# Cross-attention block followed by a top-two mixture-of-experts feed-forward layer

A Trainium2 kernel in Tile, and a series of changes to it. Each change is traced through the code, then its result is given.

The outer loop walks eight groups of 512 tokens: `queries`, `probabilities`, `attend` and `project` run on the tensor, vector, scalar and GpSimd engines, with the steps of group `g - 1` mixed into those of group `g`. Routed rows go to a DRAM table, and `run_slots` then takes them expert by expert: token and weight loads run ahead, `transposed` turns the rows, a hidden layer with Silu fills `hT`, and `combine` of the preceding slot follows. With the eight experts of the test `NA` is 9; slots `NA` to `NA + 10` are wide, and their hidden layer uses `first_sums` and `hidden_by_quarters`, a scheme of seven products per block pair whose `f0` loop has more than one step. Tiles rotate through tags with few slots (`ps1` four, `ps2` two, `hidden` two, `nT` three), while `kept` tiles are fixed buffers reused for tokens, outputs and `sx`. Tile orders accesses by data dependence and slots, and `pinned` additionally calls `tc.keep_in_program_order` on an instruction.

## The inputs

The reference program's inputs, by name, type and shape:

~~~text
x: float32 [4, 1024, 256]
ctx_1024: float32 [4, 64, 256]
g_xattn: float32 [1]
g_ffn: float32 [1]
L0_xattn_w_qs: float32 [16, 256, 64]
L0_xattn_w_ks: float32 [16, 256, 64]
L0_xattn_w_vs: float32 [16, 256, 64]
L0_xattn_w_proj: float32 [256, 1024]
L0_xattn_b_proj: float32 [256]
L0_ffn_gate_w: float32 [8, 256]
L0_ffn_w1: float32 [8, 256, 1024]
L0_ffn_w2: float32 [8, 1024, 256]
~~~

## The kernel

This version passes the check below. Parts that the changes do not touch are left out, as marked.

~~~python
from contextlib import ExitStack, nullcontext
import concourse.bass as bass
import concourse.tile as tile
from concourse import mybir
from concourse._compat import with_exitstack
from concourse.masks import make_identity
F32 = mybir.dt.float32
I32 = mybir.dt.int32
AF = mybir.ActivationFunctionType
ALU = mybir.AluOpType
AX = mybir.AxisListType
PSUM = bass.MemoryType.PSUM
P = 128
EPS = 1e-5
NOWHERE = 1 << 20
@with_exitstack
def kernel_body(
    ctx: ExitStack,
    tc: tile.TileContext,
    x: bass.AP,
    context: bass.AP,
    g_xattn: bass.AP,
# ... lines 23 to 32 left out
):
    nc = tc.nc
    B, L, D = x.shape
    M = context.shape[1]
    H, _, DK = w_qs.shape
    E, _, F = w1.shape
    assert (D, M, DK, H % 2, F % P) == (256, 64, 64, 0, 0)
    T = 4
    G = T * P
    NG = B * L // G
    GB = L // G
    NP = H // 2
    NC = D // P
    NF = F // P
    N = B * L
    S = 2 * P
    NS = (2 * N + E * (S - 1)) // S
    SPARE = NS - 2 * N // S
    HG = NG // 2
    NA = -(-(2 * HG * G - E * (S - 1)) // S)
    NB = NS - NA
    SIXES, FIVES = 6, 5
    NW = SIXES + FIVES
    OFTEN, RARELY = 20, 22
    HALF = P // 2
    SPAN = N + 6 * HALF
    BEHIND = 12 * S
    Q = 32
    RW = D + 8
    const = ctx.enter_context(tc.tile_pool(name="const", bufs=1))
    blocks = ctx.enter_context(tc.tile_pool(name="blocks", bufs=1))
    shares = {"group": 8, "weight": 7, "hidden": 2}
    soft = ctx.enter_context(tc.tile_pool(name="soft", bufs=2))
    npool = ctx.enter_context(tc.tile_pool(name="n", bufs=3))
    rows = ctx.enter_context(tc.tile_pool(name="rows", bufs=2))
    work = ctx.enter_context(tc.tile_pool(name="work", bufs=3))
    routed = ctx.enter_context(tc.tile_pool(name="routed", bufs=6))
    small = ctx.enter_context(tc.tile_pool(name="small", bufs=3))
    ps2 = ctx.enter_context(tc.tile_pool(name="ps2", bufs=2, space=PSUM))
    ps1 = ctx.enter_context(tc.tile_pool(name="ps1", bufs=4, space=PSUM))
    def block(shape, name, share):
        return blocks.tile(shape, F32, tag=share, bufs=shares[share], name=name)
    def bank(name, spare=False):
        if spare:
            return ps2.tile([P, 2, 512], F32, tag="ps2", name=name)[:, 0]
        return ps1.tile([P, 512], F32, tag="ps1", name=name)
    xf = x.rearrange("b l d -> (b l) d").rearrange("(g t p) d -> g p t d", p=P, t=T)
    of = out.rearrange("b l d -> (b l) d").rearrange("(g t p) d -> g p t d", p=P, t=T)
    ctx_sb = soft.tile([P, NC, D], F32, tag="pr", name="ctx_sb")
# ... lines 82 to 84 left out
    dram = ctx.enter_context(tc.tile_pool(name="dram", bufs=1, space=bass.MemoryType.DRAM))
    table_rows = E * SPAN + BEHIND
    table = dram.tile([table_rows, RW], F32, tag="table", name="table")
    outf = out.rearrange("b l d -> (b l) d")
    kept = [const.tile([P, T * RW], F32, tag=f"x{g}", name=f"x{g}") for g in range(NG)]
# ... lines 90 to 93 left out
    def later(load):
        for first in first_loads:
            tc.add_manual_dep(
                load.ins,
                first.ins.name,
                mybir.DependencyInfo(mybir.DependencyClass.Sync, mybir.DependencyReason.DATA),
                reason="in turn",
            )
        return load
    def load_heads(w, name, queues, share, heads_of):
        t = block([P, NC, H, DK], name, share)
        def load(heads):
            return [
                later(
                    queue.dma_start(
                        t[:, c, heads], w[heads, c * P : (c + 1) * P, :].rearrange("h p k -> p h k")
                    )
                )
                for c, queue in enumerate(queues)
            ]
# ... lines 114 to 129 left out
    bias = const.tile([P, D], F32, tag="bias", name="bias")
    nc.sync.dma_start(bias, b_proj.partition_broadcast(P))
    tg = const.tile([P, 2], F32, tag="tg", name="tg")
    nc.sync.dma_start(tg[:, 0:1], g_xattn.partition_broadcast(P))
    nc.sync.dma_start(tg[:, 1:2], g_ffn.partition_broadcast(P))
    W = P // T
    gw = const.tile([P, NC, W], F32, tag="gw", name="gw")
# ... lines 137 to 145 left out
    ident = const.tile([P, P], F32, tag="ident", name="ident")
# ... lines 147 to 149 left out
    eps = const.tile([P, 1], F32, tag="eps", name="eps")
    nc.vector.memset(eps, EPS)
    power = const.tile([P, 1], F32, tag="power", name="power")
    nc.vector.memset(power, -0.5)
    before = const.tile([P, E, E], F32, tag="before", name="before")
# ... lines 155 to 157 left out
    earlier = const.tile([P, P], F32, tag="earlier", name="earlier")
# ... lines 159 to 162 left out
    ones = const.tile([P, P], F32, tag="ones", name="ones")
    nc.gpsimd.memset(ones, 1.0)
    start_row = const.tile([P, E], F32, tag="start_row", name="start_row")
    nc.gpsimd.iota(start_row, pattern=[[SPAN, E]], base=0, channel_multiplier=0, allow_small_or_imprecise_dtypes=True)
    token = const.tile([P, N // P], I32, tag="token", name="token")
    nc.gpsimd.iota(token, pattern=[[P, N // P]], base=0, channel_multiplier=1)
    edge = const.tile([1, N // HALF + 1], F32, tag="edge", name="edge")
    nc.gpsimd.iota(edge, pattern=[[HALF, N // HALF + 1]], base=0, channel_multiplier=0, allow_small_or_imprecise_dtypes=True)
    slot_no = const.tile([1, NB], F32, tag="slot_no", name="slot_no")
    nc.gpsimd.iota(slot_no, pattern=[[1, NB]], base=0, channel_multiplier=0, allow_small_or_imprecise_dtypes=True)
    next_expert = const.tile([1, 3 * E], F32, tag="next_expert", name="next_expert")
# ... lines 174 to 176 left out
    second_half = const.tile([P, 1], I32, tag="second_half", name="second_half")
    nc.gpsimd.memset(second_half, 0)
    nc.gpsimd.memset(second_half[HALF:], 1)
    taken = const.tile([P, E], F32, tag="taken", name="taken")
# ... lines 181 to 186 left out
    empty = const.tile([P, RW], F32, tag="empty", name="empty")
# ... lines 188 to 191 left out
    def apart(tensor, dma, part=None, behind=()):
        writers = [writer for name in behind for writer in written[name]]
        tc.declare_no_dep(dma.ins, group=tensor, keep=writers, reason="different rows")
        tc.add_to_no_dep_group(tensor, dma.ins)
        for writer in writers:
            tc.add_manual_dep(
                dma.ins,
                writer.name,
                mybir.DependencyInfo(mybir.DependencyClass.Sync, mybir.DependencyReason.DATA),
                reason="rows of the part",
            )
        if part:
            written.setdefault(part, []).append(dma.ins)
    def clear(i, n):
        r = table_rows // P // n
        apart(
            "table",
            nc.sync.dma_start(
                table.rearrange("(i p r) w -> i p r w", p=P, r=r)[i],
                empty.unsqueeze(1).to_broadcast([P, r, RW]),
            ),
            "cleared",
        )
    def pinned(instruction, pin=True):
        if pin:
            tc.keep_in_program_order(instruction)
    def ln_stats(groups, name):
        n = len(groups) * T
        mv = small.tile([P, n, 2], F32, tag="mv", name=f"mv_{name}")
        for i in range(n):
            st = small.tile([P, 6], F32, tag="st", name=f"st_{name}_{i}")
# ... lines 223 to 225 left out
        rstd = small.tile([P, n, 1], F32, tag="rstd", name=f"rstd_{name}")
# ... lines 227 to 233 left out
    def ln_norm(g, stats, name):
        mv, rstd = stats[g]
        nT[g] = npool.tile([P, NC, G], F32, tag="nT", name=f"nT_{name}_{g}")
# ... lines 237 to 240 left out
        elif first:
            keep = npool.tile([P, T, D], F32, tag="nT", name=f"keep_{name}_{g}")
        pt = [bank(f"pt_{name}_{g}_{c}", first) for c in range(NC)]
        for t in range(T):
            xn = keep[:, t, :] if keep is not None else work.tile([P, D], F32, tag="xn", name=f"xn_{name}_{g}_{t}")
# ... lines 246 to 258 left out
    def add_bias(g):
        nc.gpsimd.tensor_tensor(
            xg[g], xg[g], bias.unsqueeze(1).to_broadcast([P, T, D]), ALU.add
        )
    def transposed_context():
# ... lines 264 to 272 left out
        ctxT = npool.tile([P, NC, B * M], F32, tag="nT", name="ctxT")
# ... lines 274 to 290 left out
    def place_keys(p0, pk):
        pkv = pk.rearrange("p i (b m) -> p b i m", m=M)
        for j in range(2):
            rows = slice(j * DK, (j + 1) * DK)
            for h, to in enumerate(keys_of):
                to = to[rows, :, p0 : p0 + 2, j * M : (j + 1) * M]
                of = pkv[rows, h * B // 2 : (h + 1) * B // 2]
                copy = nc.vector.tensor_copy if j else nc.scalar.copy
                pinned(copy(to, of))
    def values(ctxT):
        n = 512 // P
        for b0 in range(0, B, 2):
            for p0 in range(0, NP, n):
# ... lines 304 to 321 left out
                yield
    def halves(name, share="group"):
        return [block([P, NP // 2, G], f"{name}_{i}", share) for i in range(2)]
    def of_pair(t, p):
        return t[p // (NP // 2)][:, p % (NP // 2), :]
    def queries(g, qT, pairs):
        for p in pairs:
            pq = bank(f"pq_{g}_{p}")
            for c in range(NC):
                product = nc.tensor.matmul(
                    pq,
                    wq[:, c, p * P : (p + 1) * P],
                    nT[g][:, c, :],
                    start=(c == 0),
                    stop=(c == NC - 1),
                )
                pinned(product, (g, p, c) == (0, 0, 0))
            nc.scalar.copy(of_pair(qT, p), pq)
    newest = []
    def probabilities(g, t, qT):
        sc = ps2.tile([P, NP // 2, 2, 2, M], F32, tag="ps2", name=f"sc_{g}_{t}")
# ... lines 343 to 351 left out
        mx = small.tile([P, H], F32, tag="mx", name=f"mx_{g}_{t}")
        nc.vector.tensor_reduce(mx, scv, AX.X, ALU.max)
        pr = soft.tile([P, H, M], F32, tag="pr", name=f"pr_{g}_{t}")
# ... lines 355 to 358 left out
        sm = small.tile([P, H], F32, tag="sm", name=f"sm_{g}_{t}")
# ... lines 360 to 365 left out
        return pr
    def transpose_probabilities(g, t, pr, aT):
        prv = pr.rearrange("p (i j) m -> p i (j m)", j=2)
        n = 512 // P
        for p0 in range(0, NP, n):
            pt = bank(f"pa_{g}_{t}_{p0}")
            for i in range(n):
                nc.tensor.transpose(pt[:, i * P : (i + 1) * P], prv[:, p0 + i, :], ident)
            nc.scalar.copy(
                aT[p0 // n][:, :, t * P : (t + 1) * P], pt.rearrange("p (i q) -> p i q", i=n)
            )
    def attend(g, pairs, qT, aT):
        for q in range(pairs[0] // 2, pairs[-1] // 2 + 1):
            po = [bank(f"po_{g}_{2 * q + j}") for j in range(2)]
            for r in range(2):
                for j in range(2):
                    half = slice(j * M, (j + 1) * M)
                    i = q * 2 + r
                    nc.tensor.matmul(
                        po[j][r * DK : (r + 1) * DK],
                        vs[half, g // GB, i, :],
                        of_pair(aT, i)[half],
                        start=True,
                        stop=True,
                    )
            for j in range(2):
                own = of_pair(qT, 2 * q + j)
                nc.vector.tensor_tensor(own, po[j], own, ALU.mult)
    def project(g, qT, t0):
        pp = bank(f"pp_{g}_{t0}").rearrange("p (t d) -> p t d", d=D)
        for i in range(2):
            t = t0 + i
            for p in range(NP):
                nc.tensor.matmul(
                    pp[:, i, :],
                    of_pair(qT, p)[:, t * P : (t + 1) * P],
                    wp[:, p, :],
                    start=(p == 0),
                    stop=(p == NP - 1),
                )
        nc.vector.scalar_tensor_tensor(
            xg[g][:, t0 : t0 + 2, :], pp, tg[:, 0:1], xg[g][:, t0 : t0 + 2, :], ALU.mult, ALU.add
        )
    R = GB * T
    def scores_of(shape, name):
        return small.tile([P] + shape, F32, tag=name.split("_")[0], bufs=1, name=name)
    def logits(g, lg):
# ... lines 413 to 422 left out
        lT = work.tile([P, D], F32, tag="xn", name=f"lT_{g}")[:, :P]
# ... lines 424 to 430 left out
    def route(lg, name):
        cmp = soft.tile([P, 2, R, E, E], F32, tag="pr", name=f"cmp_{name}")
# ... lines 433 to 462 left out
    def place(groups, routing, name):
# ... lines 464 to 474 left out
        of_choice = soft.tile([P, 2, 2, R, E], F32, tag="pr", name=f"of_choice_{name}")
# ... lines 476 to 478 left out
        found = small.tile([P, 2, 2, R], F32, tag="found", bufs=1, name=f"found_{name}")
        nc.vector.tensor_reduce(found, of_choice, AX.X, ALU.add)
        to_row = routed.tile([P, 2, R], I32, tag="to_row", bufs=B, name=f"to_row_{name}")
# ... lines 482 to 486 left out
    def weigh(groups, places):
        _, found = places
        for i, g in enumerate(groups):
            for k in range(2):
                w = (D + 3, 0)[k]
                nc.vector.tensor_copy(
                    wider_rows[g][:, :, w : w + 1], found[:, k, 1, i * T : (i + 1) * T].unsqueeze(2)
                )
# ... lines 495 to 509 left out
    def counts(name):
        pn = bank(f"pn_{name}")[:, :E]
        nc.tensor.matmul(pn, ones, taken, start=True, stop=True)
        count = const.tile([1, E], F32, tag=f"count_{name}", name=f"count_{name}")
        nc.vector.tensor_copy(count, pn[0:1, :])
        return count
    def edges_past(count, step, n, op, name, lowest=0):
        e = count.shape[1]
        full = soft.tile([1, e, n], F32, tag="pr", name=f"full_{name}")
        nc.vector.tensor_tensor(
            full,
            count.unsqueeze(2).to_broadcast([1, e, n]),
            edge[:, lowest : lowest + (n - 1) * step + 1 : step].unsqueeze(1).to_broadcast([1, e, n]),
            op,
        )
        past = const.tile([1, e], F32, tag=f"past_{name}", name=f"past_{name}")
        nc.vector.tensor_reduce(past, full, AX.X, ALU.add)
        return past
    def sum_before(slots, name):
        terms = soft.tile([1, E, E], F32, tag="pr", name=f"terms_{name}")
        nc.vector.tensor_tensor(
            terms, before[0:1], slots.unsqueeze(1).to_broadcast([1, E, E]), ALU.mult
        )
        total = const.tile([1, E], F32, tag=f"total_{name}", name=f"total_{name}")
        nc.vector.tensor_reduce(total, terms, AX.X, ALU.add)
        return total
    def vector(shape, name):
        return const.tile([1] + shape, F32, tag=name, name=name)
    def units_past(of, end, name):
        n, e = of.shape[1], end.shape[1]
        past = soft.tile([1, n, e], F32, tag="pr", name=f"behind_{name}")
        nc.vector.tensor_tensor(
            past,
            of.unsqueeze(2).to_broadcast([1, n, e]),
            end.unsqueeze(1).to_broadcast([1, n, e]),
            ALU.is_ge,
        )
        return past
    def sum_of_past(past, steps, out, name):
        n, e = past.shape[1:]
        terms = soft.tile([1, n, e], F32, tag="pr", name=f"steps_{name}")
        nc.vector.tensor_tensor(terms, past, steps.unsqueeze(1).to_broadcast([1, n, e]), ALU.mult)
        nc.vector.tensor_reduce(out, terms, AX.X, ALU.add)
    def early_table():
# ... lines 554 to 556 left out
        left = sum_before(slots, "a")
        nc.vector.tensor_scalar(left, left, -1.0, float(NA), ALU.mult, ALU.add)
        nc.vector.tensor_scalar(left, left, 0.0, None, ALU.max)
        nc.vector.tensor_tensor(slots, slots, left, ALU.min)
# ... lines 561 to 563 left out
        nc.vector.tensor_scalar(skip, slots, -float(S), float(SPAN), ALU.mult, ALU.add)
        past = units_past(slot_no[:, :NA], end, "a")
        where = vector([2, NA], "where_a")
        nc.vector.tensor_reduce(where[:, 0], past, AX.X, ALU.add)
        nc.vector.tensor_scalar(where[:, 0], where[:, 0], float(E - 1), None, ALU.min)
        sum_of_past(past, skip, where[:, 1], "skip_a")
        nc.vector.scalar_tensor_tensor(
            where[:, 1], slot_no[:, :NA], float(S), where[:, 1], ALU.mult, ALU.add
        )
        table = const.tile([1, 2, NA], I32, tag="table_a", name="table_a")
        nc.vector.tensor_copy(table, where)
        return table, slots
    def late_table(done):
        count = counts("b")
        v = nc.vector
        def total(of, name):
            out = vector([1], name)
            v.tensor_reduce(out, of, AX.X, ALU.add)
            return out
        def granted(wanted, limit, name):
            given = sum_before(wanted, name)
            v.tensor_scalar(given, given, -1.0, limit, ALU.mult, ALU.add)
            v.scalar_tensor_tensor(given, given, 0.0, wanted, ALU.max, ALU.min)
            return given
# ... lines 588 to 664 left out
        in_use = const.tile([1, 1], I32, tag="in_use", name="in_use")
# ... lines 666 to 689 left out
        table = const.tile([1, 3, NB], I32, tag="table_b", name="table_b")
        nc.vector.tensor_copy(table, where)
        return table, in_use
    flat = [t[:, : T * D].rearrange("p (t d) -> p t d", d=D) for t in kept]
    inputs = [flat[g][:, i : i + 2] for i in (0, 2) for g in range(HG - 1)], flat[HG:] + flat[2:HG]
    def places(s):
        late, at = (0, s) if s < NA else (1, s - NA)
        return inputs[late][at % len(inputs[late])][:, : 3 if is_wide(s) else 2]
    issued = []
    def tokens_of(s):
        return HG * G if s < NA else N
    def is_wide(s):
        return NA <= s < NA + NW
    def is_half(s):
        return NA + SIXES <= s < NA + NW
    def number(s, row, top):
        of, i = (tables[0], s) if s < NA else (tables[1], s - NA)
        _, values = nc.values_load_multi_w_load_instructions(
            of[0:1, row, i : i + 1],
            engines=[mybir.EngineType.SP],
            min_val=0,
            max_val=top,
            bass_reorder=False,
        )
        return values[0]
    def behind_loads():
        return tc.issue_after(issued[-1]) if issued else nullcontext()
    def load_tokens(s):
        blocks = 3 if is_wide(s) else 2
        ids = routed.tile([P, 3, 2, 2], F32, tag="ids", name=f"ids_{s}")[:, :blocks]
        xin = places(s)
        parts = [(1, 0, 2), (2, 2, 3)][: blocks - 1]
        behind = ["cleared", "table0"] if s < NA else ["cleared", "table0", "table1"]
        assert entered >= (HG if s < NA else NG) * T * 2
        inq = xin.rearrange("p t (i w) -> p (t i) w", w=D // 4)
        for row, first, last in parts:
            n = HALF if row == 2 and is_half(s) else (last - first) * P
            with behind_loads():
                r = number(s, row, table_rows - n)
            of = table[bass.ds(r, n), :]
            for k, w in enumerate((0, D + 2)):
                for p in range(0, P, min(n, P)):
                    rows_of = slice(p, p + min(n, P))
                    with tc.issue_after(load.ins) if k or p else nullcontext():
                        load = nc.sync.dma_start(
                            ids[rows_of, first:last, k],
                            of[:, w : w + 2].rearrange("(t p) c -> p t c", p=min(n, P)),
                        )
                    apart("table", load, behind=behind)
            for c in range(P // Q):
                with tc.issue_after(load.ins):
                    load = nc.sync.dma_start(
                        inq[c * Q : (c + 1) * Q, first * 4 : first * 4 + n // Q],
                        of[:, 2 + c * (D // 4) : 2 + (c + 1) * (D // 4)].rearrange("(i j) w -> j i w", j=Q),
                    )
# ... lines 745 to 747 left out
    def load_weights(s):
        with behind_loads():
            e = number(s, 0, E - 1)
        w = s - NA
        share = "weight" if s < NA or w % 2 == 0 else "group"
        a = block([P, NC, F], f"w1_{s}", share)
        nc.sync.dma_start(a, w1[bass.ds(e, 1)].rearrange("o (p c) f -> p (o c) f", p=P))
        b = block([P, NF, D], f"w2_{s}", share)
        issued[:] = [
            nc.sync.dma_start(b, w2[bass.ds(e, 1)].rearrange("o (c p) d -> p (o c) d", p=P)).ins
        ]
        return a, b
    def behind_softmax():
        return tc.issue_after(newest[0]) if newest else nullcontext()
    def behind_sums():
        return tc.issue_after(newest[1]) if newest else nullcontext()
    def transposed(s, xin):
        blocks = xin.shape[1]
        n = S + HALF if is_half(s) else blocks * P
        pool, tag = (rows, "xT") if blocks == 2 else (npool, "nT")
        xT = pool.tile([P, NC, n], F32, tag=tag, name=f"xT_{s}")
        turn = nc.vector.transpose(
            xT.rearrange("p c (i j) -> p i c j", j=Q),
            xin.rearrange("p t (i m c) -> p (t i) c m", c=NC, m=Q)[:, : n // Q],
        )
        pinned(turn, in_order)
        return xT
    def hidden(s, a, xT):
        n = xT.shape[2]
        if is_wide(s):
            share = "hidden" if (s - NA) % 2 == 0 else "group"
            hT = [block([P, NF // 2, n], f"hT_{s}_{i}", share) for i in range(2)]
        else:
            hT = [block([P, NF, n], f"hT_{s}", "hidden")]
        per_tile = NF // len(hT)
        step = 4 if attention_ends and not is_wide(s) else 2
        for f0 in range(0, NF, step):
            if not attention_ends:
                ph = bank(f"ph_{s}_{f0}").rearrange("p (i n) -> p i n", i=2)
            elif is_wide(s):
                ph = ps2.tile([P, 2, 512], F32, tag="ps2", name=f"ph_{s}_{f0}")[:, :, :n]
            else:
                ph = ps2.tile([P, step, n], F32, tag="ps2", name=f"ph_{s}_{f0}")
            for i in range(step):
                f = f0 + i
                for c in range(NC):
                    nc.tensor.matmul(
                        ph[:, i, :],
                        a[:, c, f * P : (f + 1) * P],
                        xT[:, c, :],
                        start=(c == 0),
                        stop=(c == NC - 1),
                    )
            f1 = f0 % per_tile
            nc.scalar.activation(hT[f0 // per_tile][:, f1 : f1 + step, :], ph, AF.Silu)
            yield hT
    attention_ends = in_order = False
    def first_sums(s, a, xT):
        half = NF // 2 * P
        sa = block([P, 4, half], f"sa_{s}", "weight")
        w = [[a[:, c, f * half : (f + 1) * half] for c in range(NC)] for f in range(2)]
        h = xT.shape[2] // 2
        sx = kept[(s + 1) % 2][:, : 4 * h].rearrange("p (q n) -> p q n", n=h)
        x = [[xT[:, c, t * h : (t + 1) * h] for t in range(2)] for c in range(NC)]
        for out_, in0, in1, op in (
            (sa[:, 0], w[1][0], w[1][1], ALU.add),
            (sa[:, 1], sa[:, 0], w[0][0], ALU.subtract),
            (sx[:, 0], x[0][1], x[0][0], ALU.subtract),
            (sx[:, 1], x[1][1], sx[:, 0], ALU.subtract),
            (sa[:, 2], w[0][0], w[1][0], ALU.subtract),
            (sx[:, 2], x[1][1], x[0][1], ALU.subtract),
            (sa[:, 3], w[0][1], sa[:, 1], ALU.subtract),
            (sx[:, 3], x[1][0], sx[:, 1], ALU.subtract),
        ):
            pinned(nc.vector.tensor_tensor(out_, in0, in1, op), in_order)
        return w, x, sa, sx
    def hidden_by_quarters(s, n, sums):
        w, x, sa, sx = sums
        h = n // 2
        share = "hidden" if s > NA and (s - NA) % 2 == 0 else "group"
        hT = [block([P, NF // 2, n], f"hT_{s}_{i}", share) for i in range(2)]
        per = 2
        for f0 in range(0, NF // 2, per):
            q = [bank(f"ph_{s}_{f0}_{i}")[:, : per * h].rearrange("p (f n) -> p f n", n=h) for i in range(4)]
            u = soft.tile([P, 2, per * h], F32, tag="pr", name=f"u_{s}_{f0}")
            u2, u3 = (u[:, i].rearrange("p (f n) -> p f n", n=h) for i in range(2))
            to = [[hT[f][:, f0 : f0 + per, t * h : (t + 1) * h] for t in range(2)] for f in range(2)]
            def product(to, left, right, onto=False):
                for f in range(per):
                    pinned(
                        nc.tensor.matmul(
                            to[:, f, :],
                            left[:, (f0 + f) * P : (f0 + f + 1) * P],
                            right,
                            start=not onto and f == 0,
                            stop=True,
                            skip_group_check=onto or f > 0,
                        )
                    )
            def plus(to, of, other):
                pinned(nc.vector.tensor_tensor(to, of, other, ALU.add))
            def leave_hidden(f, t, of=None):
                pinned(nc.scalar.activation(to[f][t], to[f][t] if of is None else of, AF.Silu))
            product(q[0], w[0][0], x[0][0])
            pinned(nc.scalar.copy(u2, q[0]))
            product(q[1], sa[:, 1], sx[:, 1])
            plus(u2, q[1], u2)
            product(q[2], sa[:, 2], sx[:, 2])
            plus(u3, q[2], u2)
            product(q[3], sa[:, 0], sx[:, 0])
            plus(to[1][1], q[3], u3)
            leave_hidden(1, 1)
            product(q[0], w[0][1], x[1][0], True)
            leave_hidden(0, 0, q[0])
            product(q[2], w[1][1], sx[:, 3], True)
            plus(to[1][0], q[2], u2)
            leave_hidden(1, 0)
            product(q[3], sa[:, 3], x[1][1], True)
            plus(to[0][1], q[3], u2)
            leave_hidden(0, 1)
            yield hT
    def by_quarters(s):
        return NA + NW <= s < NA + OFTEN - 2
    def quarter_sums(s, b, hT):
        half = [hT[0][:, : NF // 2], hT[0][:, NF // 2 :]] if len(hT) == 1 else hT
        h = [[half[f][:, :, t * P : (t + 1) * P] for f in range(2)] for t in range(2)]
        w = [[b[:, f * NF // 2 : (f + 1) * NF // 2, d * P : (d + 1) * P] for d in range(2)] for f in range(2)]
# ... lines 875 to 888 left out
    def pair_of_blocks(s, ids, y, sums, scatter):
        h, w, sh, sw = sums
        weight = [ids[:, t, 0, 0:1] for t in range(2)]
        scaled = [work.tile([P, D], F32, tag="xn", name=f"q_{s}_{i}") for i in range(2)]
        plain, other = (t.rearrange("p (t d) -> p t d", d=P) for t in scaled)
        out_of = [[y[:, t, d * P : (d + 1) * P] for d in range(2)] for t in range(2)]
        def product(to, left, right, onto=False):
            for f in range(NF // 2):
                nc.tensor.matmul(
                    to,
                    left[:, f, :],
                    right[:, f, :],
                    start=not onto and f == 0,
                    stop=f == NF // 2 - 1,
                    skip_group_check=onto,
                )
        def weighted(to, of, t, plus):
            nc.vector.scalar_tensor_tensor(to, of, weight[t], plus, ALU.mult, ALU.add)
        q = [bank(f"q_{s}_{i}")[:, :P] for i in range(4)]
        product(q[0], h[0][0], w[0][0])
        for t in range(2):
            nc.scalar.activation(plain[:, t], q[0], AF.Copy, scale=weight[t])
        product(q[1], sh[:, 1], sw[:, 1])
        for t in range(2):
            weighted(plain[:, t], q[1], t, plain[:, t])
        product(q[2], sh[:, 2], sw[:, 2])
        weighted(other[:, 1], q[2], 1, plain[:, 1])
        product(q[3], sh[:, 0], sw[:, 0])
        weighted(out_of[1][1], q[3], 1, other[:, 1])
        yield
        product(q[0], h[0][1], w[1][0], True)
        nc.scalar.activation(out_of[0][0], q[0], AF.Copy, scale=weight[0])
        product(q[2], h[1][1], sw[:, 3], True)
        weighted(out_of[1][0], q[2], 1, plain[:, 1])
        scatter(1)
        product(q[3], sh[:, 3], w[1][1], True)
        weighted(out_of[0][1], q[3], 0, plain[:, 0])
        scatter(0)
        yield
    def combine(s, ids, b, y, hT, sums):
        blocks = ids.shape[1]
        n = tokens_of(s)
        of_rows = ids.bitcast(I32)
# ... lines 932 to 940 left out
        behind = [f"slot{s - 1}"] if s else ["out0"]
        if s == NA:
            behind.append("out1")
        gathered = None
        if s == NA + OFTEN - 1:
            gathered = flat[0]
            for t in range(blocks):
# ... lines 948 to 955 left out
                apart("out", gather, behind=behind)
        def width(t):
            return D // 2 if t == 2 and is_half(s) else D
        def scatter(t):
            w = width(t)
            rows_of = n * D // w
            with behind_softmax():
# ... lines 963 to 972 left out
        def add(t):
            weight = ids[:, t, 0, 0:1]
            if gathered is None:
                scaled = nc.vector.tensor_scalar(y[:, t, : width(t)], py[t], weight, None, ALU.mult)
                pinned(scaled, in_order)
            else:
                nc.vector.scalar_tensor_tensor(y[:, t], py[t], weight, gathered[:, t], ALU.mult, ALU.add)
            scatter(t)
        each = attention_ends
        per_tile = NF // len(hT)
        alone = range(blocks)
        if sums:
            yield from pair_of_blocks(s, ids, y, sums, scatter)
            alone = range(2, blocks)
        if attention_ends:
            py = {t: bank(f"py_{s}_{t}", in_order)[:, : width(t)] for t in alone}
        else:
            both = bank(f"py_{s}").rearrange("p (t d) -> p t d", d=D)
            py = [both[:, t, :] for t in range(blocks)]
        for t in alone:
            w = width(t)
            m = P * w // D
            for f in range(NF):
                for i in range(D // w):
                    product = nc.tensor.matmul(
                        py[t][i * m : (i + 1) * m],
                        hT[f // per_tile][:, f % per_tile, t * P : t * P + m],
                        b[:, f, i * w : (i + 1) * w],
                        start=(f == 0),
                        stop=(f == NF - 1),
                    )
                    pinned(product, in_order)
            if each:
                add(t)
            yield
        if not each:
            for t in range(blocks):
                add(t)
    tables = []
    def run_slots(slots):
        nonlocal in_order
        ahead = 3
        issued.clear()
        tokens, weights = {}, {}
        def load(s):
            if s in slots:
                weights[s] = load_weights(s)
        def load_next(s):
            if s in slots:
                tokens[s] = load_tokens(s)
        for s in slots[:ahead]:
            load(s)
            load_next(s)
        load_next(slots[0] + ahead)
        yield
        yield
        xT = transposed(slots[0], tokens[slots[0]][1])
        yield
        pending = first = None
        for s in slots:
            in_order = is_wide(s)
            a, b = weights.pop(s)
            ids, xin = tokens.pop(s)
            if s == slots[-1] and pending:
                yield from combine(*pending)
                pending = None
            for hT in hidden_by_quarters(s, xT.shape[2], first) if first else hidden(s, a, xT):
                yield
            first = None
            if s + 1 in slots:
                xT = transposed(s + 1, tokens[s + 1][1])
                if is_wide(s + 1):
                    first = first_sums(s + 1, weights[s + 1][0], xT)
                yield
            if pending:
                yield from combine(*pending)
            pending = (s, ids, b, xin, hT, quarter_sums(s, b, hT) if by_quarters(s) else None)
            load(s + ahead)
            load_next(s + ahead + 1)
        yield from combine(*pending)
    idle = bank("idle")
    for i in range(12):
        pinned(nc.tensor.transpose(idle[:, i % T * P : (i % T + 1) * P], ident, ident))
    ctxT = transposed_context()
    pk = {p0: keys(ctxT, p0) for p0 in (0, 2)}
    stats = ln_stats([0], "a0")
    ln_norm(0, stats, "a")
    for p0 in (0, 2):
        place_keys(p0, pk[p0])
    for p0 in (4, 6):
        place_keys(p0, keys(ctxT, p0))
    stats = ln_stats(list(range(1, GB)), "a1")
    pending_values = values(ctxT)
    held = {}
    def finish(g, step):
        qT, aT = held[g]
        if step == 1:
            attend(g, range(NP // 2, NP), qT, aT)
        elif step >= 2:
            project(g, qT, (step - 2) * 2)
    def leave(g):
        apart("out", nc.scalar.dma_start(of[g], xg[g]), f"out{g // HG}")
    second = {}
    entered = 0
    done = in_use = None
    def after(g, step):
        nonlocal entered
        groups = list(range(g - GB + 1, g + 1))
        if step == 0:
            second.update(ln_stats(groups, f"b{g}"))
        elif step == 1:
            second["logits"] = scores_of([R, E], f"lg_{g}")
            ln_norm(groups[0], second, "b")
            logits(groups[0], second["logits"])
        elif step == 2:
            for h in groups[1:]:
                ln_norm(h, second, "b")
                logits(h, second["logits"])
        elif step == 3:
            second["routing"] = route(second["logits"], f"{g}")
        if step >= 4:
            if step == 4:
                weigh(groups, second["places"])
            first, last = min(6 * (step - 4), 2 * R), min(6 * (step - 3), 2 * R)
            with behind_softmax():
                for i in range(first, last):
                    enter(groups, second["places"], i // R, [i % R])
            entered += last - first
    def placing(g):
        nonlocal done, in_use
        second["places"] = place(list(range(g - GB + 1, g + 1)), second["routing"], f"{g}")
        if g == HG - 1:
            of_slots, done = early_table()
            tables.append(of_slots)
        elif g == NG - 1:
            of_slots, in_use = late_table(done)
            tables.append(of_slots)
    slots = run_slots(range(NA + OFTEN))
    pieces = {HG + 2: (0, 0, 1, 1), HG + 3: (3, 3, 2, 2), HG + 4: (3, 3, 3, 3)}
    last = None
    assert B * (H // 8) == 2 * T
    parts = [
        {1: ([0, 1, 2], [3, 4], [5, 6], [7]), 2: ([], [], [], [0, 1])},
        {2: ([2, 3, 4], [5], [6], [7])},
    ]
    parts += [{g + 1: ([0, 1, 2, 3], [4, 5], [6], [7])} for g in range(2, NG - 1)] + [{}, {}]
    value_parts = (2, 1, 1, 0)
    qTs = [halves("qT_0")]
    queries(0, qTs[0], range(NP - 2))
    ln_norm(1, stats, "a")
    queries(0, qTs[0], range(NP - 2, NP))
    for g in range(NG + 1):
        attention_ends = g == NG
        if g < NG:
            qT, aT = qTs[g], halves(f"aT_{g}", "hidden" if g % 2 and g + 1 < NG else "group")
            held[g] = (qT, aT)
        for h in parts[g]:
            if h == len(qTs):
                qTs.append(halves(f"qT_{h}"))
        for t in range(T):
            if t == 0 and g >= 2:
                leave(g - 2)
            if g < NG:
                pr = probabilities(g, t, qT)
            if last:
                transpose_probabilities(*last)
            b = (g - GB - 1) // GB
            ends, behind = b * GB + GB - 1, (g - GB - 1) % GB * T + t if b >= 0 else -1
            if behind == T:
                placing(ends)
            if g and t == 1:
                attend(g - 1, range(NP // 2), *held[g - 1])
            for h, pairs in parts[g].items():
                queries(h, qTs[h], pairs[t])
            if 0 <= g - 1 < NG:
                finish(g - 1, t)
            last = (g, t, pr, aT) if g < NG else None
            if g == 0:
                for _ in range(value_parts[t]):
                    next(pending_values)
            if behind >= 0:
                after(ends, behind)
            if g == 0 and t == 1:
                tc.keep_in_program_order(nc.scalar.activation(tg, tg, AF.Tanh))
                tc.keep_in_program_order(
# ... lines 1158 to 1161 left out
            if g + 2 < NG:
                if t == 0 and (g + 2) % GB == 0:
                    stats = ln_stats(list(range(g + 2, g + 2 + GB)), f"a{g + 2}")
                elif t == 2:
                    ln_norm(g + 2, stats, "a")
                    add_bias(g + 2)
# ... lines 1168 to 1171 left out
    leave(NG - 1)
    for step in range(2 * T):
        if step == T:
            placing(NG - 1)
        after(NG - 1, step)
        for _ in range((1, 1, 1, 2, 1, 1, 1, 1)[step]):
            next(slots)
    for _ in slots:
# ... lines 1180 to 1184 left out
    with tc.If(used[0] > OFTEN):
        for _ in run_slots(range(NA + OFTEN, NA + RARELY)):
            pass
        with tc.If(used[0] > RARELY):
            for _ in run_slots(range(NA + RARELY, NS)):
                pass
_INS = [
# ... lines 1192 to 1194 left out
_TRANSPOSED = {"L0_xattn_w_proj", "L0_ffn_gate_w"}
_OUTS = [((4, 1024, 256), "float32")]
def kernel(**inputs):
# ... lines 1198 to 1204 left out
    for name in _INS:
# ... lines 1206 to 1208 left out
        args.append(nc.dram_tensor(f"in_{name}_dram", a.shape, _mybir.dt.from_np(a.dtype), kind="ExternalInput").ap())
    for i, (shape, dtype) in enumerate(_OUTS):
        dt = _mybir.dt.from_np(_np.dtype(dtype))
        args.append(nc.dram_tensor(f"out_{i}_dram", shape, dt, kind="ExternalOutput").ap())
# ... lines 1213 to 1217 left out
~~~

## The check

Each version is built for the chip and then run in the instruction-level simulator with its race detector on. The run must end, and the outputs must be finite and agree with the reference within bounds. A version can fail by a data race (a PSUM bank conflict among them), a semaphore race, a deadlock, NaN or inf, wrong values, a read of memory that it has not written, or a refusal by the build. The simulator fills memory that was never written with NaN and refuses most reads of bytes that still belong to an earlier tile. Tile gives a tile its slot at its first write; tiles of one tag take their slots in the order in which the code first writes them, while other ready work may be reordered; a deadlock over slots is found when the kernel is built.

## Change 1, to the kernel above

~~~diff
--- before.py
+++ after.py
@@ -1001,7 +1001,6 @@
                         start=(f == 0),
                         stop=(f == NF - 1),
                     )
-                    pinned(product, in_order)
             if each:
                 add(t)
             yield
@@ -1010,7 +1009,6 @@
                 add(t)
     tables = []
     def run_slots(slots):
-        nonlocal in_order
         ahead = 3
         issued.clear()
         tokens, weights = {}, {}
~~~

The change drops the `pinned` call on the matmuls of `combine` and the `nonlocal in_order` declaration in `run_slots`, so the assignment there binds a local name. Two things are to be checked: whether the `py` tiles, now taken from `ps1`, and the four `q` banks of `hidden_by_quarters` always get slots, and whether the instructions still pinned there can follow unpinned `transposed` and `first_sums`.

`bank` with a false `spare` allocates from `ps1`, which has four slots. Within one `f0` step the code writes four `q` tiles, and `nc.scalar.copy(u2, q[0])`, the `plus` calls and `leave_hidden` read them all before the next step opens four more. In `combine`, `add(t)` reads `py[t]` before the matmuls of the next `t`. Slot `NA` takes `hT` from `group`, so its `leave_hidden` does not wait for the later `combine` of slot `NA - 1`. In these places code order has at most four live `ps1` tiles, and first writes of the tag keep that order. A `q` or `py` tile waits only for readers standing earlier in the code, and pins hold to the same order, so no wait closes on itself.

The outer `in_order` stays `False`, so `turn` and the eight operations of `first_sums` lose their pins. The pinned `product` calls still read `xT`, `sa` and `sx` after those writes, and Tile draws that dependence from the accesses. The transpose needs loaded tokens and one of three `nT` slots, whose earlier wide holders were read by earlier `hidden_by_quarters` calls. Nothing it needs stands behind the products that wait for it.

Verdict: it passes the check.

Result: the version passed the check.

## Change 2, to the kernel above

~~~diff
--- before.py
+++ after.py
@@ -770,7 +770,6 @@
             xT.rearrange("p c (i j) -> p i c j", j=Q),
             xin.rearrange("p t (i m c) -> p (t i) c m", c=NC, m=Q)[:, : n // Q],
         )
-        pinned(turn, in_order)
         return xT
     def hidden(s, a, xT):
         n = xT.shape[2]
~~~

The change removes the call that keeps the vector transpose in `transposed` in program order while `in_order` is set. Two things are to be checked: whether the pinned additions and subtractions of `first_sums` can still be placed after the transpose that writes their `xT`, and whether each wide `xT` gets its `nT` slot from `npool` without waiting on work ordered behind it.

Of the eight operations in `first_sums`, four write `sx` and read slices of `xT`; the others touch only `w` and `sa`. The transpose writes `xT` earlier in the code, so Tile keeps that read-after-write edge whether `turn` is pinned or not. The transpose reads `xin`, whose loads `load_next(s + ahead + 1)` put into the code three iterations earlier. No pinned vector operation behind it feeds it, so it can always be placed, and the pinned `first_sums` operations then follow.

Tag `nT` of `npool` has three slots. In iteration `s` the code reaches `transposed(s + 1, ...)` after `hidden_by_quarters` of slot `s` has made its last read of `xT_s`, and the readers of older wide `xT` tiles stand earlier still. The new tile waits only for readers that stand earlier in the code, and pinned order agrees with code order. The narrow slot after the last wide one takes `xT` from `rows`, where `hidden` of earlier narrow slots has already read the old holders. Neither wait points at later work, and the data are unchanged.

Verdict: it passes the check.

Result: the version passed the check.

## Change 3, to the kernel above

~~~diff
--- before.py
+++ after.py
@@ -828,7 +828,8 @@
         hT = [block([P, NF // 2, n], f"hT_{s}_{i}", share) for i in range(2)]
         per = 2
         for f0 in range(0, NF // 2, per):
-            q = [bank(f"ph_{s}_{f0}_{i}")[:, : per * h].rearrange("p (f n) -> p f n", n=h) for i in range(4)]
+            banks = [ps2.tile([P, 2, 512], F32, tag="ps2", name=f"ph_{s}_{f0}_{i}") for i in range(2)]
+            q = [banks[i // 2][:, i % 2, : per * h].rearrange("p (f n) -> p f n", n=h) for i in range(4)]
             u = soft.tile([P, 2, per * h], F32, tag="pr", name=f"u_{s}_{f0}")
             u2, u3 = (u[:, i].rearrange("p (f n) -> p f n", n=h) for i in range(2))
             to = [[hT[f][:, f0 : f0 + per, t * h : (t + 1) * h] for t in range(2)] for f in range(2)]
@@ -985,7 +986,7 @@
             yield from pair_of_blocks(s, ids, y, sums, scatter)
             alone = range(2, blocks)
         if attention_ends:
-            py = {t: bank(f"py_{s}_{t}", in_order)[:, : width(t)] for t in alone}
+            py = {t: bank(f"py_{s}_{t}")[:, : width(t)] for t in alone}
         else:
             both = bank(f"py_{s}").rearrange("p (t d) -> p t d", d=D)
             py = [both[:, t, :] for t in range(blocks)]
@@ -1140,10 +1141,12 @@
             ends, behind = b * GB + GB - 1, (g - GB - 1) % GB * T + t if b >= 0 else -1
             if behind == T:
                 placing(ends)
-            if g and t == 1:
-                attend(g - 1, range(NP // 2), *held[g - 1])
-            for h, pairs in parts[g].items():
-                queries(h, qTs[h], pairs[t])
+            asked = [(h, p) for h, pairs in parts[g].items() for p in pairs[t]]
+            for q in range(NP // 2):
+                if g and t == 1:
+                    attend(g - 1, range(2 * q, 2 * q + 2), *held[g - 1])
+                for h, p in asked[q : q + 1] if q + 1 < NP // 2 else asked[q:]:
+                    queries(h, qTs[h], [p])
             if 0 <= g - 1 < NG:
                 finish(g - 1, t)
             last = (g, t, pr, aT) if g < NG else None
~~~

The change puts the quarter products in two `ps2` tiles and `py` in `ps1`, and interleaves `attend`, now four calls of two pairs each, with `queries` at `t == 1`. Two things are to be checked: whether the `ps2` tiles in `hidden_by_quarters` rotate without a wait that cannot end, and whether `attend`, counting `finish`, multiplies every part of `qT` by `po` exactly once.

Each entry of `banks` is a `ps2` tile of two 512-float banks, so the four `q` occupy two tiles, and the tag has two slots. One `f0` step reads all four through `nc.scalar.copy`, `plus` and `leave_hidden` before the next step's first `product`. Slot `NA` takes `hT` from `group`, so those reads do not need the `combine` of slot `NA - 1` that follows, and `py` now uses `ps1`. Every wait for a `ps2` slot ends with a reader standing earlier, so the rotation proceeds.

`NP` is 8. At `t == 1` the new loop calls `attend` with `range(2 * q, 2 * q + 2)` for `q` from 0 to 3, which covers pairs 0 to 7. Then `finish(g - 1, t)` runs, and its `step == 1` branch still calls `attend(g, range(NP // 2, NP), qT, aT)`. `attend` ends in `nc.vector.tensor_tensor(own, po[j], own, ALU.mult)`, in place. `aT` and `vs` are unchanged, so pairs 4 to 7 are multiplied by the same `po` twice. `project` sums all eight pairs, and every group's `xg` is wrong.

Verdict: it gives wrong values.

Result: the version gave wrong values.

~~~text
output 0 (4, 1024, 256): relative error 1.583e+00 (under 2e-2 is asked for); farthest at (2, 383, 253): 20.95022201538086 for -2.756519079208374
~~~

## Change 4, to the kernel above

~~~diff
--- before.py
+++ after.py
@@ -824,11 +824,12 @@
     def hidden_by_quarters(s, n, sums):
         w, x, sa, sx = sums
         h = n // 2
-        share = "hidden" if s > NA and (s - NA) % 2 == 0 else "group"
+        share = "hidden" if (s - NA) % 2 == 0 else "group"
         hT = [block([P, NF // 2, n], f"hT_{s}_{i}", share) for i in range(2)]
         per = 2
         for f0 in range(0, NF // 2, per):
-            q = [bank(f"ph_{s}_{f0}_{i}")[:, : per * h].rearrange("p (f n) -> p f n", n=h) for i in range(4)]
+            banks = [ps2.tile([P, 2, 512], F32, tag="ps2", name=f"ph_{s}_{f0}_{i}") for i in range(2)]
+            q = [banks[i // 2][:, i % 2, : per * h].rearrange("p (f n) -> p f n", n=h) for i in range(4)]
             u = soft.tile([P, 2, per * h], F32, tag="pr", name=f"u_{s}_{f0}")
             u2, u3 = (u[:, i].rearrange("p (f n) -> p f n", n=h) for i in range(2))
             to = [[hT[f][:, f0 : f0 + per, t * h : (t + 1) * h] for t in range(2)] for f in range(2)]
@@ -985,7 +986,7 @@
             yield from pair_of_blocks(s, ids, y, sums, scatter)
             alone = range(2, blocks)
         if attention_ends:
-            py = {t: bank(f"py_{s}_{t}", in_order)[:, : width(t)] for t in alone}
+            py = {t: bank(f"py_{s}_{t}")[:, : width(t)] for t in alone}
         else:
             both = bank(f"py_{s}").rearrange("p (t d) -> p t d", d=D)
             py = [both[:, t, :] for t in range(blocks)]
@@ -1066,9 +1067,7 @@
     held = {}
     def finish(g, step):
         qT, aT = held[g]
-        if step == 1:
-            attend(g, range(NP // 2, NP), qT, aT)
-        elif step >= 2:
+        if step >= 2:
             project(g, qT, (step - 2) * 2)
     def leave(g):
         apart("out", nc.scalar.dma_start(of[g], xg[g]), f"out{g // HG}")
@@ -1140,10 +1139,12 @@
             ends, behind = b * GB + GB - 1, (g - GB - 1) % GB * T + t if b >= 0 else -1
             if behind == T:
                 placing(ends)
-            if g and t == 1:
-                attend(g - 1, range(NP // 2), *held[g - 1])
-            for h, pairs in parts[g].items():
-                queries(h, qTs[h], pairs[t])
+            asked = [(h, p) for h, pairs in parts[g].items() for p in pairs[t]]
+            for q in range(NP // 2):
+                if g and t == 1:
+                    attend(g - 1, range(2 * q, 2 * q + 2), *held[g - 1])
+                for h, p in asked[q : q + 1] if q + 1 < NP // 2 else asked[q:]:
+                    queries(h, qTs[h], [p])
             if 0 <= g - 1 < NG:
                 finish(g - 1, t)
             last = (g, t, pr, aT) if g < NG else None
~~~

The change gives slot `NA` the `hidden` share for `hT`, moves the quarter products to `ps2` and `py` to `ps1`, and issues all of `attend` between `queries` at `t == 1`. Two things are to be checked: whether `attend` covers each pair once before `project`, and whether slot `NA` can take two `hidden` slots before the pinned `combine` of slot `NA - 1`.

At `t == 1` the loop calls `attend` with `range(2 * q, 2 * q + 2)` for `q` from 0 to 3, so pairs 0 to 7 are each multiplied once. `finish` only calls `project`, at steps 2 and 3. This place holds.

Tag `hidden` has two slots. `hT` of slot `NA - 1` holds one until the matmuls of its `combine`, which the code places after `hidden_by_quarters` of slot `NA`; `in_order` is true there, so they are pinned behind every `product`. In the first `f0` step `plus(to[1][1], q[3], u3)` gives `hT[1]` the second slot. `leave_hidden(0, 0, q[0])` makes the first write of `hT[0]` and needs a third.

Meanwhile the final `q[0]` stays unread, and so does the final `q[3]`, since `plus(to[0][1], q[3], u2)` also writes `hT[0]`. Both `ps2` slots stay held. The second step's `product(q[0], w[0][0], x[0][0])` needs another, so the pinned tensor order stops before `combine`. Slot `NA - 1` never releases `hT`, and the circle closes.

Verdict: it deadlocks.

Result: the version deadlocked.

~~~text
DeadlockException: Deadlock detected!
Tile hT_9_0_4267 (needed by I-4287, InstActivation from kernel.py::851) is waiting for a slot of tag 'hidden' of pool 'blocks' (bufs=2); all of that tag's slots are held by hT_8_4160, hT_9_1_4268.
Tile ph_9_2_0_4296 (needed by I-4299, InstMatmult from kernel.py::839) is waiting for a slot of tag 'ps2' of pool 'ps2' (bufs=2); all of that tag's slots are held by ph_9_0_0_4269, ph_9_0_1_4270.
If the tiles on a line above must be live at the same time, raise bufs= for their tag or give some of them another tag.
  line 1214, in kernel: with _tile.TileContext(nc) as tc:
~~~

## Change 5, to the kernel above

~~~diff
--- before.py
+++ after.py
@@ -807,7 +807,7 @@
         sa = block([P, 4, half], f"sa_{s}", "weight")
         w = [[a[:, c, f * half : (f + 1) * half] for c in range(NC)] for f in range(2)]
         h = xT.shape[2] // 2
-        sx = kept[(s + 1) % 2][:, : 4 * h].rearrange("p (q n) -> p q n", n=h)
+        sx = kept[s % 2][:, : 4 * h].rearrange("p (q n) -> p q n", n=h)
         x = [[xT[:, c, t * h : (t + 1) * h] for t in range(2)] for c in range(NC)]
         for out_, in0, in1, op in (
             (sa[:, 0], w[1][0], w[1][1], ALU.add),
@@ -828,7 +828,8 @@
         hT = [block([P, NF // 2, n], f"hT_{s}_{i}", share) for i in range(2)]
         per = 2
         for f0 in range(0, NF // 2, per):
-            q = [bank(f"ph_{s}_{f0}_{i}")[:, : per * h].rearrange("p (f n) -> p f n", n=h) for i in range(4)]
+            banks = [ps2.tile([P, 2, 512], F32, tag="ps2", name=f"ph_{s}_{f0}_{i}") for i in range(2)]
+            q = [banks[i // 2][:, i % 2, : per * h].rearrange("p (f n) -> p f n", n=h) for i in range(4)]
             u = soft.tile([P, 2, per * h], F32, tag="pr", name=f"u_{s}_{f0}")
             u2, u3 = (u[:, i].rearrange("p (f n) -> p f n", n=h) for i in range(2))
             to = [[hT[f][:, f0 : f0 + per, t * h : (t + 1) * h] for t in range(2)] for f in range(2)]
@@ -985,7 +986,7 @@
             yield from pair_of_blocks(s, ids, y, sums, scatter)
             alone = range(2, blocks)
         if attention_ends:
-            py = {t: bank(f"py_{s}_{t}", in_order)[:, : width(t)] for t in alone}
+            py = {t: bank(f"py_{s}_{t}")[:, : width(t)] for t in alone}
         else:
             both = bank(f"py_{s}").rearrange("p (t d) -> p t d", d=D)
             py = [both[:, t, :] for t in range(blocks)]
@@ -1066,9 +1067,7 @@
     held = {}
     def finish(g, step):
         qT, aT = held[g]
-        if step == 1:
-            attend(g, range(NP // 2, NP), qT, aT)
-        elif step >= 2:
+        if step >= 2:
             project(g, qT, (step - 2) * 2)
     def leave(g):
         apart("out", nc.scalar.dma_start(of[g], xg[g]), f"out{g // HG}")
@@ -1140,10 +1139,12 @@
             ends, behind = b * GB + GB - 1, (g - GB - 1) % GB * T + t if b >= 0 else -1
             if behind == T:
                 placing(ends)
-            if g and t == 1:
-                attend(g - 1, range(NP // 2), *held[g - 1])
-            for h, pairs in parts[g].items():
-                queries(h, qTs[h], pairs[t])
+            asked = [(h, p) for h, pairs in parts[g].items() for p in pairs[t]]
+            for q in range(NP // 2):
+                if g and t == 1:
+                    attend(g - 1, range(2 * q, 2 * q + 2), *held[g - 1])
+                for h, p in asked[q : q + 1] if q + 1 < NP // 2 else asked[q:]:
+                    queries(h, qTs[h], [p])
             if 0 <= g - 1 < NG:
                 finish(g - 1, t)
             last = (g, t, pr, aT) if g < NG else None
~~~

The change swaps the parity of the `kept` tile that holds `sx`, moves the quarter products to `ps2` and `py` to `ps1`, and issues all of `attend` between `queries` at `t == 1`. Two things are to be checked: whether `kept[s % 2]` stays untouched by any pending slot's `y` until `hidden_by_quarters` has read `sx`, and whether `attend` covers every pair once before `project`.

With `NA` at 9, `places(7)` is `inputs[0][1]`, which is `flat[1][:, 0:2]`: elements 0 to 511 of `kept[1]`. That view is slot 7's `xin` and later its `y`. Slot 9 has 384 columns, so `h` is 192, and its `sx` now fills elements 0 to 767 of `kept[9 % 2]`, the same tile.

In iteration 8 the code calls `first_sums` for slot 9 and only then `yield from combine(*pending)`, where the pending slot is 7. Its `add` writes `y[:, 0]` and `y[:, 1]`, elements 0 to 511. Tile keeps the two writes in code order, so there is no race, but `sx[:, 0]`, `sx[:, 1]` and 128 of the 192 columns of `sx[:, 2]` now hold slot 7's expert outputs. In iteration 9 `product(q[1], sa[:, 1], sx[:, 1])` multiplies them, and slot 9's hidden layer is wrong.

`attend` is sound: the loop over `q` covers pairs 0 to 7 once at `t == 1`, and `finish` calls only `project`, at steps 2 and 3.

Verdict: it gives wrong values.

Result: the version gave wrong values.

~~~text
output 0 (4, 1024, 256): relative error 8.082e-02 (under 2e-2 is asked for); farthest at (3, 22, 189): -3.9332597255706787 for -1.0678495168685913
~~~

## Change 6, on top of change 1

~~~diff
--- before.py
+++ after.py
@@ -766,11 +766,10 @@
         n = S + HALF if is_half(s) else blocks * P
         pool, tag = (rows, "xT") if blocks == 2 else (npool, "nT")
         xT = pool.tile([P, NC, n], F32, tag=tag, name=f"xT_{s}")
-        turn = nc.vector.transpose(
+        nc.vector.transpose(
             xT.rearrange("p c (i j) -> p i c j", j=Q),
             xin.rearrange("p t (i m c) -> p (t i) c m", c=NC, m=Q)[:, : n // Q],
         )
-        pinned(turn, in_order)
         return xT
     def hidden(s, a, xT):
         n = xT.shape[2]
@@ -985,7 +984,7 @@
             yield from pair_of_blocks(s, ids, y, sums, scatter)
             alone = range(2, blocks)
         if attention_ends:
-            py = {t: bank(f"py_{s}_{t}", in_order)[:, : width(t)] for t in alone}
+            py = {t: bank(f"py_{s}_{t}")[:, : width(t)] for t in alone}
         else:
             both = bank(f"py_{s}").rearrange("p (t d) -> p t d", d=D)
             py = [both[:, t, :] for t in range(blocks)]
@@ -994,7 +993,7 @@
             m = P * w // D
             for f in range(NF):
                 for i in range(D // w):
-                    product = nc.tensor.matmul(
+                    nc.tensor.matmul(
                         py[t][i * m : (i + 1) * m],
                         hT[f // per_tile][:, f % per_tile, t * P : t * P + m],
                         b[:, f, i * w : (i + 1) * w],
@@ -1026,21 +1025,17 @@
         yield
         xT = transposed(slots[0], tokens[slots[0]][1])
         yield
-        pending = first = None
+        pending = None
         for s in slots:
-            in_order = is_wide(s)
             a, b = weights.pop(s)
             ids, xin = tokens.pop(s)
             if s == slots[-1] and pending:
                 yield from combine(*pending)
                 pending = None
-            for hT in hidden_by_quarters(s, xT.shape[2], first) if first else hidden(s, a, xT):
+            for hT in hidden(s, a, xT):
                 yield
-            first = None
             if s + 1 in slots:
                 xT = transposed(s + 1, tokens[s + 1][1])
-                if is_wide(s + 1):
-                    first = first_sums(s + 1, weights[s + 1][0], xT)
                 yield
             if pending:
                 yield from combine(*pending)
@@ -1064,9 +1059,7 @@
     held = {}
     def finish(g, step):
         qT, aT = held[g]
-        if step == 1:
-            attend(g, range(NP // 2, NP), qT, aT)
-        elif step >= 2:
+        if step >= 2:
             project(g, qT, (step - 2) * 2)
     def leave(g):
         apart("out", nc.scalar.dma_start(of[g], xg[g]), f"out{g // HG}")
@@ -1138,10 +1131,12 @@
             ends, behind = b * GB + GB - 1, (g - GB - 1) % GB * T + t if b >= 0 else -1
             if behind == T:
                 placing(ends)
-            if g and t == 1:
-                attend(g - 1, range(NP // 2), *held[g - 1])
-            for h, pairs in parts[g].items():
-                queries(h, qTs[h], pairs[t])
+            asked = [(h, p) for h, pairs in parts[g].items() for p in pairs[t]]
+            for q in range(NP // 2):
+                if g and t == 1:
+                    attend(g - 1, range(2 * q, 2 * q + 2), *held[g - 1])
+                for h, p in asked[q : q + 1] if q + 1 < NP // 2 else asked[q:]:
+                    queries(h, qTs[h], [p])
             if 0 <= g - 1 < NG:
                 finish(g - 1, t)
             last = (g, t, pr, aT) if g < NG else None
~~~

The change runs wide slots through `hidden` instead of `first_sums` and `hidden_by_quarters`, drops more pins, and issues all of `attend` between `queries` at `t == 1`. Two things are to be checked: whether slot `NA` can obtain both `hidden` slots for `hT` while `combine` of slot `NA - 1` comes later in the code, and whether `attend` covers every pair once before `project`.

For slot `NA`, `hidden` makes two tiles with share `hidden`, a tag of two slots. `combine` of slot `NA - 2` stands earlier, so `hT[0]` gets a slot at `f0 = 0`. `hT[1]` is first written at `f0 = NF // 2` and must wait for `hT` of slot `NA - 1`, whose readers are the later `combine` matmuls. Those are unpinned, and the outer `in_order` is `False`, so `scaled` is too. They need finished `hT`, loaded weights and a `ps1` tile, while `ph` of slot `NA` lives in `ps2`. They can therefore be placed ahead of the waiting activation, and the slot is released. Slot `NA + NW` waits on the unpinned `combine` of the slot before it in the same manner. `hidden` sums both `c` halves directly, so the values are complete.

At `t == 1` the loop over `q` from 0 to 3 attends pairs 0 to 7 once each, and `asked[q:]` in the last turn issues all remaining queries. `finish` no longer attends; `project` first reads `qT` at step 2, after every multiplication.

Verdict: it passes the check.

Result: the version passed the check.

## Change 7, to the kernel above

~~~diff
--- before.py
+++ after.py
@@ -828,7 +828,8 @@
         hT = [block([P, NF // 2, n], f"hT_{s}_{i}", share) for i in range(2)]
         per = 2
         for f0 in range(0, NF // 2, per):
-            q = [bank(f"ph_{s}_{f0}_{i}")[:, : per * h].rearrange("p (f n) -> p f n", n=h) for i in range(4)]
+            banks = [ps2.tile([P, 2, 512], F32, tag="ps2", name=f"ph_{s}_{f0}_{i}") for i in range(2)]
+            q = [banks[i // 2][:, i % 2, : per * h].rearrange("p (f n) -> p f n", n=h) for i in range(4)]
             u = soft.tile([P, 2, per * h], F32, tag="pr", name=f"u_{s}_{f0}")
             u2, u3 = (u[:, i].rearrange("p (f n) -> p f n", n=h) for i in range(2))
             to = [[hT[f][:, f0 : f0 + per, t * h : (t + 1) * h] for t in range(2)] for f in range(2)]
@@ -985,7 +986,7 @@
             yield from pair_of_blocks(s, ids, y, sums, scatter)
             alone = range(2, blocks)
         if attention_ends:
-            py = {t: bank(f"py_{s}_{t}", in_order)[:, : width(t)] for t in alone}
+            py = {t: bank(f"py_{s}_{t}")[:, : width(t)] for t in alone}
         else:
             both = bank(f"py_{s}").rearrange("p (t d) -> p t d", d=D)
             py = [both[:, t, :] for t in range(blocks)]
@@ -1066,9 +1067,7 @@
     held = {}
     def finish(g, step):
         qT, aT = held[g]
-        if step == 1:
-            attend(g, range(NP // 2, NP), qT, aT)
-        elif step >= 2:
+        if step >= 2:
             project(g, qT, (step - 2) * 2)
     def leave(g):
         apart("out", nc.scalar.dma_start(of[g], xg[g]), f"out{g // HG}")
~~~

The change puts the quarter products in two `ps2` tiles, takes `py` from `ps1`, and removes the `attend` call from `finish`. Two things are to be checked: whether the two halves of each `ps2` tile keep the accumulations of `q` apart and their slots free in time, and whether every pair of `qT` has been through `attend` before `project` reads it.

In `banks`, each half of a `ps2` tile is 512 floats, one 2 KiB bank. The Trainium skill's page "PSUM — Partial Sum Buffer" states that a starting matmul clears written-bits only within the bank it writes, so starting `q[1]` leaves `q[0]` able to accumulate later. Each step uses two tiles, the tag has two slots, and `plus`, `leave_hidden` and the scalar copy read them before the next step writes. `hT` of slot `NA` comes from `group`, so those readers do not wait on the later `combine`. This place holds.

`NP` is 8. The only remaining call is `attend(g - 1, range(NP // 2), *held[g - 1])` at `t == 1`, which covers pairs 0 to 3. `finish` at step 1 now does nothing, and at steps 2 and 3 it calls `project`. `project` loops `for p in range(NP)` over `of_pair(qT, p)`, so pairs 4 to 7 enter as bare queries, never multiplied by `po`. Their memory is written, so nothing is refused, but half of the projected sum is wrong in every group.

Verdict: it gives wrong values.

Result: the version gave wrong values.

~~~text
output 0 (4, 1024, 256): relative error 7.206e-01 (under 2e-2 is asked for); farthest at (2, 385, 114): 2.450908660888672 for -3.805183172225952
~~~
